# A change to a kernel

A Trainium2 kernel in raw Bass. Each change is traced through the code before it is run; then its result is given, and at the end why.

## The inputs

From the reference program:

~~~python
kernel_name = 'mk_seq_postln_d1_jaxref_r4_98ecc4'
~~~

The reference program's inputs, by name, type and shape:

~~~text
L0_attn_hidden: float32 [8, 512, 512]
L0_attn_time_decay: float32 [512]
L0_attn_time_first: float32 [512]
L0_attn_time_mix_key: float32 [1, 1, 512]
L0_attn_time_mix_value: float32 [1, 1, 512]
L0_attn_time_mix_receptance: float32 [1, 1, 512]
L0_attn_Wk: float32 [512, 512]
L0_attn_Wv: float32 [512, 512]
L0_attn_Wr: float32 [512, 512]
L0_attn_Wo: float32 [512, 512]
L0_ffn_router_w: float32 [8, 512]
L0_ffn_down_w: float32 [8, 16, 512]
L0_ffn_up_w: float32 [8, 512, 16]
~~~

## The kernel

This version passes the check below. Parts that the changes do not touch are left out, as marked.

~~~python
import math
from contextlib import ExitStack
import concourse.bass as bass
from concourse import mybir
F32 = mybir.dt.float32
F32R = mybir.dt.float32r
ALU = mybir.AluOpType
ACT = mybir.ActivationFunctionType
AX = mybir.AxisListType
NB, T, H = 8, 512, 512
C = H // 128
NT = T // 128
E, I = 8, 16
EI = E * I
HD = EI + E
U = NB * C
LAST = NB - 1
NEG = -1e38
EPS = 1e-5
NKT = 2 * C
NRW = 7
CLIP = 22.0
E_CLIP = math.exp(-CLIP)
TABLES = "natural_log_exp_and_others"
def rwkv_moe_postln(nc, x, xt, vec, wk, wv, wr, wo, dr, up, tri, out):
    with ExitStack() as ctx:
        def sb(name, shape, dt=F32):
            return ctx.enter_context(nc.sbuf_tensor(name, shape, dt))
        def bank(name):
            return ctx.enter_context(nc.psum_tensor(name, [128, 512], F32))
        def sem(name):
            return ctx.enter_context(nc.semaphore(name))
        WKH, WKL = sb("WKH", [128, C, H], F32R), sb("WKL", [128, C, H], F32R)
        WVH, WVL = sb("WVH", [128, C, H], F32R), sb("WVL", [128, C, H], F32R)
        WRH, WRL = sb("WRH", [128, C, H], F32R), sb("WRL", [128, C, H], F32R)
        WOH, WOL = sb("WOH", [128, C, H], F32R), sb("WOL", [128, C, H], F32R)
        DR = sb("DR", [128, C, HD])
        IDN = sb("IDN", [128, 128])
        TRI = sb("TRI", [128, E * E])
        VEC = sb("VEC", [128, 5, C])
        CST = sb("CST", [128, 7, C])
        sb("GAP0", [128, 48])
        XT = sb("XT", [128, C, T + 1])
        XN = [sb(f"XN{i}", [128, NT, H]) for i in range(2)]
        D = sb("D", [128, C, T])
        KT = sb("KT", [128, NKT, T])
        KH, KL = sb("KH", [128, C, T], F32R), sb("KL", [128, C, T], F32R)
        VH, VL = sb("VH", [128, C, T], F32R), sb("VL", [128, C, T], F32R)
        RH, RL = sb("RH", [128, C, T], F32R), sb("RL", [128, C, T], F32R)
        M = sb("M", [128, T + 1])
        sb("GAP1", [128, 8])
        EX = sb("EX", [128, 2, T])
        NUM, DEN = sb("NUM", [128, T + 1]), sb("DEN", [128, T + 1])
        NU, DQ = sb("NU", [128, T]), sb("DQ", [128, T])
        JUNK = sb("JUNK", [128, T])
        RW = sb("RW", [128, NRW, T])
        TH, TL = sb("TH", [128, C, 128], F32R), sb("TL", [128, C, 128], F32R)
        HS = [sb(f"HS{i}", [128, NT, HD]) for i in range(2)]
        GS = sb("GS", [128, 3, NT * E])
        GM = sb("GM", [128, 3, NT])
        SUM1, SQ1, LV1, RS1, NM1 = (sb(n + "1", [128, 3 * NT]) for n in ("SUM", "SQ", "LV", "RS", "NM"))
        ST, MV = sb("ST", [128, 7, 6]), sb("MV", [128, 7, 2])
        SQ2, LV2, RS2 = (sb(n + "2", [128, 3 * NT]) for n in ("SQ", "LV", "RS"))
        SUMU, NMU, ZERO = sb("SUMU", [128, 1]), sb("NMU", [128, 1]), sb("ZERO", [128, 1])
        sb("GAP2", [128, 8])
        with ExitStack() as shared:
            X1T, _, AGT, UP = (shared.enter_context(nc.sbuf_tensor(n, d, F32)) for n, d in
                               (("X1T", [128, C, T]), ("GAP3", [128, 16]), ("AGT", [128, T]), ("UP", [128, H])))
        AGL, AGH, _ = sb("AGL", [128, T], F32R), sb("AGH", [128, T], F32R), sb("X1U", [128, 2, T])
        sb("GAP4", [128, 16])
        UPH, UPL = sb("UPH", [128, H], F32R), sb("UPL", [128, H], F32R)
        PK = [bank("PK0"), bank("PK1")]
        PV, PR = bank("PV"), bank("PR")
        PP, PH, PT, PU = bank("PP"), bank("PH"), bank("PT"), bank("PU")
        UPT = KT[:, 1, :]
        TD, NTD, CC, QB = (CST[:, i, :] for i in range(4))
        KEPT = CST[:, 4:7, :]
        def full(b, which, c):
            if b == 0:
                flat = [h[:, :, :].rearrange("p n h -> p (n h)")[:, 0:T] for h in (DR, *HS)]
                return ((RW[:, 2, :], flat[0], JUNK[:, :], KT[:, NKT - 1, :]), [RW[:, 3 + i, :] for i in range(C)],
                        (AGT[:, :], UP[:, :], flat[1], flat[2]))[which][c]
            if which == 2:
                return D[:, c, :]
            return KT[:, (C * (2 * (b - 1) + which) + c) % NKT, :]
        def xn_at(t):
            b, n = divmod(t, NT)
            return XT[:, n, 1:T + 1] if b == LAST else XN[b % 2][:, n, :]
        def col(t):
            b, n = divmod(t, NT)
            i = NT * (2 if b == LAST else b % 2) + n
            return slice(i, i + 1)
        STEPS = [(b, 0, NT) for b in range(LAST)] + [(LAST, 0, NT // 2), (LAST, NT // 2, NT)]
        spare = EX[:, :, :].rearrange("p a t -> p (a t)")
        def step_of(t):
            b, n = divmod(t, NT)
            return b + (b == LAST and n >= NT // 2)
        class Part:
            def __init__(self, k):
# ... lines 100 to 104 left out
                gm = spare[:, 768:780].rearrange("p (i n) -> p i n", i=3) if tail else GM
                own = KT[:, 2:4, :] if k == LAST - 1 else X1T
                s1, s2, pairs = (M, DEN, NUM) if tail else (own[:, 0, :], own[:, 1, :], own[:, 1, :])
                self.s1, self.s2 = (a[:, EI * lo:EI * hi] for a in (s1, s2))
                self.gt, self.eq = (pairs[:, o + E * E * lo:o + E * E * hi] for o in (0, 256))
                self.hs = hs[:, lo:hi, :]
                self.gs = [gs[:, i, E * lo:E * hi] for i in range(3)]
                self.gm = [gm[:, i, lo:hi] for i in range(3)]
                self.agt = (DQ if tail else NU if k == LAST - 1 else AGH)[:, 128 * lo:128 * hi]
                self.turned_at = ((PK[0], PH)[lo // 2] if tail else PP if k == LAST - 1 else PU)[:, 0:128 * (hi - lo)]
            def tiled(self, a):
                return a.rearrange("p (n h) -> p n h", n=self.n)
        PARTS = [Part(k) for k in range(len(STEPS))]
        def tail_bank(t, *banks):
            return banks[t % NT][:, :]
        def projected_at(t):
            if t // NT == LAST:
                return tail_bank(t, PP, PT, PK[0], PH)
            return (PU if t // NT == LAST - 1 and t % 2 else PP)[:, :]
        def turned_at(t):
            return tail_bank(t, PK[1], PV, PK[1], PV) if t // NT == LAST else PT[:, :]
        def x1t_at(t):
            b, n = divmod(t, NT)
            if b == LAST:
                return D[:, :, 128 * n:128 * n + 128]
            if b == 0:
                return AGT[:, :].rearrange("p (c t) -> p c t", c=C)
            return X1T[:, 2 + t % 2, :].rearrange("p (c t) -> p c t", c=C)
        def hidden_at(t):
            return ((PR, PP)[t % 2] if t // NT == LAST else PH)[:, 0:HD]
        def up_at(t):
            if t // NT == LAST:
                return tail_bank(t, PT, PK[0], PK[1], PV)
            if t // NT == LAST - 1:
                return tail_bank(t, PV, PR, PP, PU)
            return tail_bank(t, PU, PT, PK[0], PU) if t // NT == LAST - 2 else PU[:, :]
        MEASURED = [NT * (LAST - 2) + 1, NT * LAST + 2, NT * LAST + 3]
        MEASURED1 = [NT * LAST + 1, NT * LAST + 3]
        FINISHED = [NT * LAST + 2, NT * LAST + 3]
        def normalised(t):
            return t + 1 - sum(m <= t for m in FINISHED)
        def squared(t, measured):
            return t + 1 - sum(m <= t for m in measured)
        def hs_at(t):
            p = PARTS[step_of(t)]
            return p.hs[:, t - p.tiles[0], :]
        FIRST, SPLIT = NT, NT * LAST
        ODD = 3 * C
        def by_pool(n):
            return n - (n >= ODD)
        def rw_at(u):
            b, c = divmod(u, C)
            return 2 * (C - 1) - c if b % 2 else c
        def half_at(b, c):
            return C - 1 - c if b % 2 else c
        def first_mix(which, c):
            return c + 1 + C * which if which == 2 else c + 1 + 2 * which + 2 * (c >= 2)
        def halved(t):
            return min(t, SPLIT) - FIRST
        def sems(names):
            return {n: sem("s_" + n) for n in names.split()}
# ... lines 166 to 171 left out
        SLOTS = range(U)
        def tiles_of(s):
            if s < C:
                return []
            if s < C * LAST:
                return [s - C]
            return list(range(NT * (LAST - 1), NT * LAST))[2 * (s - C * LAST):2 * (s - C * LAST) + 2]
        def batch(b):
            return 0 <= b < NB
        def gated(s):
            if s == U - 1:
                return LAST - 1
            return s // C - 2 if s % C == 1 and batch(s // C - 2) else None
        @block.sync
        def _(eng):
            def load_xt(b, c):
                if b:
                    eng.wait_ge(q["kt"], 3 * C * (b - 1) + 2 * C + c + 1)
                eng.dma_start(XT[:, c, 1:T + 1], xt[b, 128 * c:128 * c + 128, :]).then_inc(q[f"xt{c}"], 16)
            def load_xn(b, n):
                if b == LAST:
                    eng.wait_ge(q["kt"], 3 * C * NB)
                    eng.dma_start(XT[:, n, 1:T + 1], x[b, 128 * n:128 * n + 128, :]).then_inc(q[f"xt{n}"], 16)
                    return
                if b >= 2:
                    eng.wait_ge(q[f"out{n}"], 16 * (b - 1))
                eng.dma_start(XN[b % 2][:, n, :], x[b, 128 * n:128 * n + 128, :])\
                   .then_inc(q[f"x{'nm'[b % 2]}{n}"], 16)
            def store(b, n):
                if NT * b + n == FINISHED[0]:
                    eng.wait_ge(q["fin"], 1)
                else:
                    eng.wait_ge(q["nrm2"], normalised(NT * b + n))
                eng.dma_start(out[b, 128 * n:128 * n + 128, :], xn_at(NT * b + n)).then_inc(q[f"out{n}"], 16)
            def load_w(dst, src, s, lo=0, hi=H):
                eng.dma_start(dst[:, :, lo:hi], src.rearrange("(c p) n -> p c n", p=128)[:, :, lo:hi])\
                   .then_inc(q[s], 16)
# ... lines 209 to 237 left out
            for b in range(1, LAST):
                if b == LAST - 1:
                    eng.wait_ge(q["lo"], by_pool(3 * C * (LAST - 1) + C + 2))
                    eng.dma_start(UPT, up).then_inc(q["upt"], 16)
                if b >= 2:
# ... lines 243 to 246 left out
                        load_xt(b + 2, c)
                for n in range(1, NT if b >= 2 else 0):
                    store(b - 2, n)
                    load_xn(b, n)
            for n in range(NT):
                load_xn(LAST, n)
            for b in range(LAST - 2, LAST):
                for n in range(NT):
                    store(b, n)
            for n in (0, 2, 1):
                store(LAST, n)
            for n in range(NT):
                eng.wait_ge(q[f"out{n}"], 16 * NB)
        @block.tensor
        def _(eng):
            def whole(dst, stage, u, which):
                o = slice(128 * u, 128 * u + 128)
                eng.wait_ge(q[f"ws{which}{min(u, 2)}"], 16)
                for c in range(C):
                    if u == 0:
                        eng.wait_ge(q["kt"], first_mix(which, c))
                    last = eng.matmul(dst[:, :], stage[:, c, o], full(0, which, c), start=(c == 0), stop=(c == C - 1))
                return last
            def split(dst, weights, high, low, u, which, freed):
# ... lines 271 to 277 left out
                for c in range(C):
                    if first:
                        eng.wait_ge(q["hi"], C * (3 * (b - 1) + which) + c + 1)
                    eng.matmul(dst[:, :], wh[:, c, o], high[:, c, :], start=(c == 0), stop=False)
                    eng.matmul(dst[:, :], wl[:, c, o], high[:, c, :], start=False, stop=False)
                    if first and C * (3 * (b - 1) + which) + c + 1 == ODD:
                        eng.wait_ge(q["rl1"], 1)
                    elif first:
                        eng.wait_ge(q["lo"], by_pool(C * (3 * (b - 1) + which) + c + 1))
                    last = eng.matmul(dst[:, :], wh[:, c, o], low[:, c, :], start=False, stop=(c == C - 1))
                    if j == C - 1 and c < C - 1:
                        last.then_inc(q[freed], 1)
                return last
            def key(u):
                if u >= 2:
                    eng.wait_ge(q["num"], u - 1)
                last = split(PK[u % 2], (WKH, WKL), KH, KL, u, 0, "kc") if u >= C else whole(PK[u % 2], X1T, u, 0)
                last.then_inc(q["k"], 1)
            def value(u):
                eng.wait_ge(q["c"], u)
                last = split(PV, (WVH, WVL), VH, VL, u, 1, "vc") if u >= C else whole(PV, XN[0], u, 1)
                last.then_inc(q["v"], 1)
            def rec(u):
                eng.wait_ge(q["rw"], u)
                last = split(PR, (WRH, WRL), RH, RL, u, 2, "rc") if u >= C else whole(PR, XN[1], u, 2)
                last.then_inc(q["r"], 1)
            def by_high(t, chunks, high):
                for c in chunks:
                    eng.matmul(projected_at(t), high(c), WOH[:, c, :], start=(c == 0), stop=False)
                    eng.matmul(projected_at(t), high(c), WOL[:, c, :], start=False, stop=False)
            def by_low(t, chunks, low):
                for c in chunks:
                    last = eng.matmul(projected_at(t), low(c), WOH[:, c, :], start=False, stop=(c == C - 1))
                return last
            def project(t):
# ... lines 313 to 315 left out
                else:
                    eng.wait_ge(q["res"], t - (b == LAST - 1 and n > 0))
                if b == LAST - 1 and n == 1:
                    eng.wait_ge(q["res2"], NT * (LAST - 2))
                if t < FIRST:
                    if n == 0:
# ... lines 322 to 334 left out
            def tokens(t):
                return slice(128 * (t % NT), 128 * (t % NT) + 128)
            def project_high(t):
                n = t % NT
                if n == 0:
                    eng.wait_ge(q["res"], NT * LAST)
                elif n == 1:
                    eng.wait_ge(q["x1t"], NT * LAST)
                elif n == 2:
                    eng.wait_ge(q["num"], U - 1)
                else:
                    eng.wait_ge(q["hc"], NT * LAST)
                eng.wait_ge(q["rh"], C - 1)
                by_high(t, range(C - 1), lambda c: KH[:, c, tokens(t)])
            def project_low(t):
                eng.wait_ge(q["rl7"], C - 1)
                by_low(t, range(C - 1), lambda c: KL[:, c, tokens(t)])
            def project_rest(t):
                eng.wait_ge(q["rh"], C)
                by_high(t, range(C - 1, C), lambda c: KH[:, c, tokens(t)])
                eng.wait_ge(q["rl7"], C)
                by_low(t, range(C - 1, C), lambda c: KL[:, c, tokens(t)]).then_inc(q["wo_"], 1)
            def turn(t):
                b, n = divmod(t, NT)
                if t == 0:
                    eng.wait_ge(q["idn"], 1)
                elif b < LAST:
                    eng.wait_ge(q["x1t"], t)
                elif n == 0:
                    eng.wait_ge(q["num"], U)
                elif n == 1:
                    eng.wait_ge(q["c"], U)
                else:
                    eng.wait_ge(q["x1t"], t - 1)
                eng.wait_ge(q["nrp"], t + 1)
                for c in range(C):
                    last = eng.transpose(turned_at(t)[:, 128 * c:128 * c + 128],
                                         xn_at(t)[:, 128 * c:128 * c + 128], IDN[:, :])
                last.then_inc(q["tr"], 1)
            def hidden(t):
                b, n = divmod(t, NT)
                if t == 0:
                    eng.wait_ge(q["dr"], 16)
                if b == LAST and n == 0:
                    eng.wait_ge(q["rw"], U)
                elif b == LAST and n == 1:
                    eng.wait_ge(q["agc"], LAST)
                elif b == LAST:
                    eng.wait_ge(q["hc"], t - 1)
                elif t:
                    eng.wait_ge(q["hc"], t)
                eng.wait_ge(q["x1t"], t + 1)
                for c in range(C):
                    last = eng.matmul(hidden_at(t), x1t_at(t)[:, c, :], DR[:, c, :],
                                      start=(c == 0), stop=(c == C - 1))
                last.then_inc(q["h"], 1)
            def ffn_turn(k):
                p = PARTS[k]
                eng.wait_ge(q["agd"], k + 1)
                if k > LAST:
                    eng.wait_ge(q["res"], NT * NB)
                elif k == LAST:
                    eng.wait_ge(q["res2"], NT * (LAST - 2) + 3)
                elif k == LAST - 1:
                    eng.wait_ge(q["res"], NT * LAST + 1)
                elif k == LAST - 2:
                    eng.wait_ge(q["res"], NT * LAST)
                else:
                    eng.wait_ge(q["res2"], NT * k)
                for n in range(p.n):
                    o = slice(128 * n, 128 * n + 128)
                    last = eng.transpose(p.turned_at[:, o], p.s2[:, o], IDN[:, :])
                last.then_inc(q["agt"], 1)
            def ffn_up(t):
                b, n = divmod(t, NT)
                k = step_of(t)
                o = 128 * (t - PARTS[k].tiles[0])
                if t == 0:
                    eng.wait_ge(q["uph"], 1)
                    eng.wait_ge(q["upl"], 1)
                eng.wait_ge(q["agc"], k + 1)
                if k < LAST - 1 and o == 0:
                    eng.wait_ge(q["agl"], k + 1)
                if b == LAST and n == 0:
                    eng.wait_ge(q["res2"], NT * (LAST - 2) + 2)
                elif b == LAST and n == NT - 1:
                    eng.wait_ge(q["res2"], NT * (LAST - 1) + 1)
                elif b == LAST - 1 and n == 0:
                    eng.wait_ge(q["x1t"], NT * LAST + 4)
                elif b == LAST - 1 and n < NT - 1:
                    eng.wait_ge(q["hc"], NT * LAST + 2 + n)
                elif b == LAST - 2 and 0 < n < NT - 1:
                    eng.wait_ge(q["res"], NT * LAST + 1 + n)
                elif LAST - 2 <= b < LAST and n:
                    eng.wait_ge(q["res2"], NT * (LAST - 2) + (1 if b == LAST - 2 else NT))
                elif b < LAST:
                    eng.wait_ge(q["res2"], t)
                if k < LAST - 1:
                    eng.matmul(up_at(t), AGH[:, o:o + 128], UPH[:, :], start=True, stop=False)
                    eng.matmul(up_at(t), AGH[:, o:o + 128], UPL[:, :], start=False, stop=False)
                    last = eng.matmul(up_at(t), AGL[:, o:o + 128], UPH[:, :], start=False, stop=True)
                else:
                    eng.wait_ge(q["utc"], 1)
                    last = eng.matmul(up_at(t), PARTS[k].agt[:, o:o + 128], UPT, start=True, stop=True)
                last.then_inc(q["up_"], 1)
# ... lines 440 to 487 left out
            t5, t6, t7 = (NT * (LAST - i) for i in (2, 1, 0))
            hidden(t6 + 3)
            for t in range(t7, t7 + 3):
                project_high(t)
            for t in range(t7, t7 + 3):
                project_low(t)
            for t in range(t7, t7 + 3):
                project_rest(t)
            ffn_up(t5)
            project_high(t7 + 3)
            project_low(t7 + 3)
            project_rest(t7 + 3)
            turn(t7)
            ffn_turn(LAST - 1)
            turn(t7 + 1)
            hidden(t7)
            ffn_up(t5 + 1)
            turn(t7 + 2)
            hidden(t7 + 1)
            ffn_up(t5 + 2)
            turn(t7 + 3)
            hidden(t7 + 2)
            ffn_up(t5 + 3)
            hidden(t7 + 3)
            ffn_up(t6)
            ffn_turn(LAST)
            ffn_up(t6 + 1)
            ffn_up(t6 + 2)
# ... lines 516 to 520 left out
        def _(eng):
            eng.preload_act_table_set(TABLES)
            def act(s, *a, **k):
                eng.activation(*a, **k).then_inc(q[s], 1)
            def decay_gates(u):
                j, w, ex = u % C, PK[u % 2], EX
                eng.wait_ge(q["w"], u + 1)
                if u:
                    eng.wait_ge(q["num"], u)
                    eng.wait_ge(q["bb"], u)
                    eng.wait_ge(q["e"], u)
                if u == 0:
                    eng.wait_ge(q["cc"], 2)
                act("rl", ex[:, 0, :], w[:, :], ACT.Relu, scale=-1.0)
                act("rl", ex[:, 1, :], w[:, :], ACT.Relu, bias=QB[:, j:j + 1], scale=-1.0)
                act("rl", w[:, :], w[:, :], ACT.Relu)
            def decay_exps(u):
                w, ex = PK[u % 2], EX
                eng.wait_ge(q["rl"], 3 * u + 1)
                act("eb", ex[:, 0, :], ex[:, 0, :], ACT.Exp, scale=-1.0)
                eng.wait_ge(q["rl"], 3 * u + 3)
                act("ea", w[:, :], w[:, :], ACT.Exp, scale=-1.0)
                act("eq", ex[:, 1, :], ex[:, 1, :], ACT.Exp, bias=CLIP, scale=-1.0)
            def receptance(u):
                eng.wait_ge(q["r"], u + 1)
                act("rr", PR[:, :], PR[:, :], ACT.Relu, bias=CLIP)
                eng.wait_ge(q["rr"], u + 1)
                act("t", PR[:, :], PR[:, :], ACT.Exp, scale=-1.0)
            def log_g(u):
                eng.wait_ge(q["g"], u + 1)
                act("ln", PR[:, :], PR[:, :], ACT.Ln, scale=math.exp(CLIP))
            def factor(u):
                eng.wait_ge(q["ln"], u + 1)
                act("f", PR[:, :], PR[:, :], ACT.Exp, scale=-1.0)
            def highs(b, which, chunks=range(C)):
                high, done, freed = ((KH, "k", "kc"), (VH, "v", "vc"), (RH, "r", "rc"))[which]
                for c in chunks:
                    eng.wait_ge(q["kt"], C * (3 * b + which) + c + 1)
                    if b > 1 and c < C - 1:
                        eng.wait_ge(q[freed], (C - 1) * (b - 2) + c + 1)
                    elif b > 1:
                        eng.wait_ge(q[done], C * b)
                    act("hi", high[:, c, :], full(b, which, c), ACT.Copy)
            def spread(t):
                if t in MEASURED1:
                    i = MEASURED1.index(t)
                    eng.wait_ge(q["mv1"], i + 1)
                    act("lv1", LV1[:, col(t)], MV[:, 5 + i, 1:2], ACT.Ln, bias=EPS)
                else:
                    eng.wait_ge(q["res"], t + 1)
                    act("sq1", JUNK[:, :], xn_at(t), ACT.Square, bias=SUM1[:, col(t)], scale=-float(H),
                        accum_out=SQ1[:, col(t)])
                    eng.wait_ge(q["sq1"], squared(t, MEASURED1))
                    act("lv1", LV1[:, col(t)], SQ1[:, col(t)], ACT.Ln, bias=EPS, scale=float(H) ** -3)
                eng.wait_ge(q["lv1"], t + 1)
                act("rs1", RS1[:, col(t)], LV1[:, col(t)], ACT.Exp, scale=-0.5)
            def spread2(t, n=1):
                cols = slice(col(t).start, col(t).start + n)
                if t in MEASURED:
                    i = MEASURED.index(t)
                    eng.wait_ge(q["mv2"], i + n)
                    eng.activation(LV2[:, cols], MV[:, i:i + n, 1], ACT.Ln, bias=EPS).then_inc(q["lv2"], n)
                else:
                    for u in range(t, t + n):
                        eng.wait_ge(q["res2"], u + 1)
                        act("sq2", JUNK[:, :] if u == t else KT[:, 0, :], xn_at(u), ACT.Square, accum_out=SQ2[:, col(u)])
                    eng.wait_ge(q["sq2"], squared(t + n - 1, MEASURED))
                    eng.activation(LV2[:, cols], SQ2[:, cols], ACT.Ln, bias=EPS, scale=1.0 / H).then_inc(q["lv2"], n)
                eng.wait_ge(q["lv2"], t + n)
                eng.activation(RS2[:, cols], LV2[:, cols], ACT.Exp, scale=-0.5).then_inc(q["rs2"], n)
            def square2(t, junk):
                eng.wait_ge(q["res2"], t + 1)
                act("sq2", junk, xn_at(t), ACT.Square, accum_out=SQ2[:, col(t)])
            def root2(t, n):
                cols = slice(col(t).start, col(t).start + n)
                eng.wait_ge(q["sq2"], squared(t + n - 1, MEASURED))
                eng.activation(LV2[:, cols], SQ2[:, cols], ACT.Ln, bias=EPS, scale=1.0 / H).then_inc(q["lv2"], n)
                eng.wait_ge(q["lv2"], t + n)
                eng.activation(RS2[:, cols], LV2[:, cols], ACT.Exp, scale=-0.5).then_inc(q["rs2"], n)
            def turned(t):
                eng.wait_ge(q["tr"], t + 1)
                if t == NT * LAST:
                    eng.wait_ge(q["lo"], by_pool(3 * C * LAST))
                elif t == FIRST:
                    eng.wait_ge(q["wol"], 1)
                    eng.wait_ge(q["wol1"], 1)
                elif t and t < FIRST:
                    eng.wait_ge(q["h"], t)
                elif FIRST + 2 <= t < NT * LAST:
                    eng.wait_ge(q["h"], t - 1)
                act("x1t", x1t_at(t), turned_at(t).rearrange("p (c t) -> p c t", c=C), ACT.Copy)
            def halve(t):
                b, n = divmod(t, NT)
                eng.wait_ge(q["rw"], C * (b + 1))
                eng.wait_ge(q["wo_"], t)
                i = NRW - C if b % 2 else 0
                act("th", TH[:, :, :], RW[:, i:i + C, 128 * n:128 * n + 128], ACT.Copy)
            def last_highs(*chunks):
                for c in chunks:
                    eng.wait_ge(q["k"], U)
                    eng.wait_ge(q["rw"], C * LAST + c + 1)
                    act("rh", KH[:, c, :], RW[:, rw_at(C * LAST + c), :], ACT.Copy)
            def hidden_copy(t):
                eng.wait_ge(q["h"], t + 1)
                act("hc", hs_at(t), hidden_at(t), ACT.Copy)
            def ffn_in(k):
                p = PARTS[k]
                eng.wait_ge(q["hc"], p.tiles[-1] + 1)
                eng.wait_ge(q["agd"], min(k, LAST))
                if k < LAST - 1:
                    eng.wait_ge(q["up_"], NT * k)
                elif k == LAST - 1:
                    eng.wait_ge(q["lo"], by_pool(3 * C * LAST))
                act("sa", p.tiled(p.s1), p.hs[:, :, 0:EI], ACT.Relu, bias=CLIP)
                eng.wait_ge(q["gd"], k + 1)
                act("gx", p.gs[0], p.gs[0], ACT.Exp)
                eng.wait_ge(q["sa"], k + 1)
                act("se", p.s1, p.s1, ACT.Exp, scale=-1.0)
                eng.wait_ge(q["se"], k + 1)
                act("sl", p.s1, p.s1, ACT.Ln, bias=1.0, scale=math.exp(CLIP))
                eng.wait_ge(q["sl"], k + 1)
                act("sg", p.s1, p.s1, ACT.Exp, scale=-1.0)
            def ffn_out(k):
                p = PARTS[k]
                eng.wait_ge(q["agt"], k + 1)
                if k < LAST - 1:
                    eng.wait_ge(q["up_"], NT * k)
                elif k == LAST - 1:
                    eng.wait_ge(q["rw"], U)
                act("agc", p.agt, p.turned_at, ACT.Copy)
            eng.wait_ge(q["vec"], 16)
            act("etd", NTD, VEC[:, 0, :], ACT.Exp)
            def high_weights(i):
                stage, high = ((X1T, WKH), (XN[0], WVH), (XN[1], WRH))[i]
                for n in range(3):
                    eng.wait_ge(q[f"ws{i}{n}"], 16)
                act("hw", high[:, :, :], stage[:, :, :], ACT.Copy)
            def shifted(which, c):
                if which == 0:
                    eng.wait_ge(q[f"xt{c}"], 16)
                act("y", full(0, which, c), XT[:, c, 0:T], ACT.Copy, scale=KEPT[:, which, c:c + 1])
# ... lines 662 to 756 left out
                    last_highs(0, 1)
                    ffn_out(b - 2)
            t5, t6, t7 = (NT * (LAST - i) for i in (2, 1, 0))
            last_highs(3)
            ffn_in(LAST - 1)
            spread(t7)
            spread(t7 + 1)
            turned(t7)
            spread(t7 + 2)
            ffn_out(LAST - 1)
            spread2(t5)
            turned(t7 + 1)
            hidden_copy(t7)
            spread(t7 + 3)
            turned(t7 + 2)
            hidden_copy(t7 + 1)
            ffn_in(LAST)
            turned(t7 + 3)
            hidden_copy(t7 + 2)
            spread2(t5 + 1)
            square2(t5 + 2, JUNK[:, :])
            hidden_copy(t7 + 3)
            ffn_in(LAST + 1)
            ffn_out(LAST)
            square2(t5 + 3, KT[:, 0, :])
            root2(t5 + 2, 2)
            ffn_out(LAST + 1)
            spread2(t6, 2)
            spread2(t6 + 2, 2)
            spread2(t7, 2)
            spread2(t7 + 2)
            spread2(t7 + 3)
            eng.wait_ge(q["rs2"], NT * NB)
            act("fina", xn_at(t7 + 3), xn_at(t7 + 3), ACT.Copy, scale=RS2[:, col(t7 + 3)])
            eng.wait_ge(q["fina"], 1)
            eng.dma_start(out[LAST, 128 * 3:128 * 4, :], xn_at(t7 + 3)).then_inc(q["out3"], 16)
        @block.vector
        def _(eng):
            def scan_max(u):
                j = u % C
                eng.wait_ge(q["k"], u + 1)
                eng.wait_ge(q["w"], u)
                eng.tensor_tensor_scan(M[:, 1:T + 1], TD[:, j:j + 1].to_broadcast([128, T]), PK[u % 2][:, :], NEG,
                                       ALU.add, ALU.max).then_inc(q["m"], 1)
            def lead(u):
                j, pk = u % C, PK[u % 2]
                eng.wait_ge(q["m"], u + 1)
                eng.scalar_tensor_tensor(out=pk[:, :], in0=pk[:, :], scalar=NTD[:, j:j + 1],
                                         in1=M[:, 0:T], op0=ALU.add, op1=ALU.subtract).then_inc(q["w"], 1)
            def scan_den(u):
                eng.wait_ge(q["eb"], u + 1)
                eng.wait_ge(q["ea"], u + 1)
                eng.wait_ge(q["e"], u)
                eng.tensor_tensor_scan(DEN[:, 1:T + 1], PK[u % 2][:, :], EX[:, 0, :], 0.0, ALU.mult, ALU.add)\
                   .then_inc(q["den"], 1)
            def value_kept(u):
                b = EX[:, 0, :]
                eng.wait_ge(q["v"], u + 1)
                eng.wait_ge(q["den"], u + 1)
                eng.tensor_tensor(b, b, PV[:, :], ALU.mult).then_inc(q["p"], 1)
            def value_now(u):
                eng.wait_ge(q["eq"], u + 1)
                eng.wait_ge(q["p"], u + 1)
                eng.tensor_tensor(PV[:, :], EX[:, 1, :], PV[:, :], ALU.mult).then_inc(q["bb"], 1)
            def scan_num(u):
                eng.wait_ge(q["p"], u + 1)
                eng.wait_ge(q["c"], u)
                eng.tensor_tensor_scan(NUM[:, 1:T + 1], PK[u % 2][:, :], EX[:, 0, :], 0.0, ALU.mult, ALU.add)\
                   .then_inc(q["num"], 1)
            def numerator(u):
                eng.wait_ge(q["num"], u + 1)
                eng.wait_ge(q["bb"], u + 1)
                eng.wait_ge(q["rw"], u)
                eng.tensor_tensor(NU[:, :], NUM[:, 0:T], PV[:, :], ALU.add).then_inc(q["c"], 1)
            def gate(u):
                eng.wait_ge(q["e"], u + 1)
                eng.wait_ge(q["t"], u + 1)
                eng.scalar_tensor_tensor(out=PR[:, :], in0=PR[:, :], scalar=E_CLIP, in1=DQ[:, :],
                                         op0=ALU.add, op1=ALU.mult).then_inc(q["g"], 1)
            def weigh(u):
                eng.wait_ge(q["f"], u + 1)
                eng.wait_ge(q["c"], u + 1)
                if u >= NRW:
                    over = NT * ((u - NRW) // C + 1)
                    if FIRST < over <= SPLIT:
                        eng.wait_ge(q["tl"], halved(over))
                    else:
                        eng.wait_ge(q["wo_"], over)
                eng.tensor_tensor(RW[:, rw_at(u), :], NU[:, :], PR[:, :], ALU.mult).then_inc(q["rw"], 1)
            def mix(b, which, c):
                eng.wait_ge(q["d"], C * (b - 1) + c + 1)
                if which < 2:
                    i = C * (2 * (b - 1) + which) + c
                    if i >= NKT:
                        eng.wait_ge(q["lo"], by_pool(C * (3 * ((i - NKT) // (2 * C))) + (i - NKT) % (2 * C) + 1))
                if b == 1 and C * which + c == NKT - 1:
                    eng.wait_ge(q["k"], C)
                eng.scalar_tensor_tensor(out=full(b, which, c), in0=D[:, c, :], scalar=VEC[:, 2 + which, c:c + 1],
                                         in1=XT[:, c, 0:T], op0=ALU.mult, op1=ALU.add).then_inc(q["kt"], 1)
            def first_mixes(which, *chunks):
                for c in chunks:
                    eng.wait_ge(q["y"], first_mix(which, c))
                    eng.scalar_tensor_tensor(out=full(0, which, c), in0=XT[:, c, 1:T + 1], scalar=VEC[:, 2 + which, c:c + 1],
                                             in1=full(0, which, c), op0=ALU.mult, op1=ALU.add).then_inc(q["kt"], 1)
            def mixes(b, which, *chunks):
                if batch(b):
                    for c in chunks:
                        mix(b, which, c)
            def residual(t):
                b, n = divmod(t, NT)
                if b == LAST:
                    eng.wait_ge(q[f"xt{n}"], 16 * (NB + 1))
                else:
                    eng.wait_ge(q[f"x{'nm'[b % 2]}{n}"], 16 * (b // 2 + 1))
                eng.wait_ge(q["wo_"], t + 1)
                eng.scalar_tensor_tensor(out=xn_at(t), in0=projected_at(t), scalar=1.0, in1=xn_at(t), op0=ALU.mult,
                                         op1=ALU.add, accum_out=SUM1[:, col(t)]).then_inc(q["res"], 1)
            def residual2(t):
                eng.wait_ge(q["up_"], t + 1)
                eng.tensor_tensor(xn_at(t), up_at(t), xn_at(t), ALU.add).then_inc(q["res2"], 1)
            def moments(t):
                i = MEASURED1.index(t)
                eng.wait_ge(q["res"], t + 1)
                eng.bn_stats(ST[:, 5 + i, :], xn_at(t)).then_inc(q["st1"], 1)
                eng.wait_ge(q["st1"], i + 1)
                eng.bn_aggr(MV[:, 5 + i, :], ST[:, 5 + i, :]).then_inc(q["mv1"], 1)
            def finish(t):
                eng.wait_ge(q["rs2"], t + 1)
                eng.tensor_scalar(xn_at(t), xn_at(t), RS2[:, col(t)], None, ALU.mult).then_inc(q["fin"], 1)
            def moments2(t):
                i = MEASURED.index(t)
                eng.wait_ge(q["res2"], t + 1)
                eng.bn_stats(ST[:, i, :], xn_at(t)).then_inc(q["st2"], 1)
                eng.wait_ge(q["st2"], i + 1)
                eng.bn_aggr(MV[:, i, :], ST[:, i, :]).then_inc(q["mv2"], 1)
            def over(a, n):
                return a.unsqueeze(2).to_broadcast([128, n, E])
            def gate_scores(k):
                p = PARTS[k]
                eng.wait_ge(q["hc"], p.tiles[-1] + 1)
                eng.tensor_reduce(p.gm[0], p.hs[:, :, EI:HD], AX.X, ALU.max).then_inc(q["gm"], 1)
                eng.wait_ge(q["gm"], k + 1)
                eng.tensor_tensor(p.tiled(p.gs[0]), p.hs[:, :, EI:HD], over(p.gm[0], p.n), ALU.subtract)\
                   .then_inc(q["gd"], 1)
            def gate_top(k):
                p = PARTS[k]
                def pick(i):
                    return p.hs[:, :, EI:HD].unsqueeze(i).to_broadcast([128, p.n, E, E])
                gt, eq = (g.rearrange("p (n e f) -> p n e f", n=p.n, e=E) for g in (p.gt, p.eq))
                tri = TRI[:, :].rearrange("p (e f) -> p e f", e=E).unsqueeze(1).to_broadcast([128, p.n, E, E])
                if k == 0:
                    eng.wait_ge(q["tri"], 16)
                if k < LAST:
                    eng.wait_ge(q["agd"], k)
                if k < LAST - 1:
                    eng.wait_ge(q["up_"], NT * k)
                elif k == LAST - 1:
                    eng.wait_ge(q["lo"], by_pool(3 * C * LAST))
                eng.tensor_tensor(eq, pick(2), pick(3), ALU.is_equal).then_inc(q["ge"], 1)
                eng.tensor_tensor(gt, pick(2), pick(3), ALU.is_gt).then_inc(q["gt"], 1)
                eng.wait_ge(q["ge"], k + 1)
                eng.tensor_tensor(eq, eq, tri, ALU.mult).then_inc(q["gq"], 1)
                eng.wait_ge(q["gx"], k + 1)
                eng.tensor_reduce(p.gm[1], p.tiled(p.gs[0]), AX.X, ALU.add).then_inc(q["gs"], 1)
                eng.wait_ge(q["gq"], k + 1)
                eng.wait_ge(q["gt"], k + 1)
                eng.tensor_tensor(p.gt, p.gt, p.eq, ALU.add).then_inc(q["ga"], 1)
                eng.wait_ge(q["gs"], k + 1)
                eng.reciprocal(p.gm[2], p.gm[1]).then_inc(q["gr"], 1)
                eng.wait_ge(q["ga"], k + 1)
                eng.tensor_reduce(p.tiled(p.gs[2]), gt, AX.X, ALU.add).then_inc(q["gk"], 1)
                eng.wait_ge(q["gr"], k + 1)
                eng.tensor_tensor(p.tiled(p.gs[1]), p.tiled(p.gs[0]), over(p.gm[2], p.n), ALU.mult)\
                   .then_inc(q["gw"], 1)
                eng.wait_ge(q["gw"], k + 1)
                eng.wait_ge(q["gk"], k + 1)
                eng.scalar_tensor_tensor(out=p.gs[2], in0=p.gs[2], scalar=2.0, in1=p.gs[1],
                                         op0=ALU.is_lt, op1=ALU.mult).then_inc(q["gg"], 1)
            def gated_low(k):
                eng.wait_ge(q["agc"], k + 1)
                eng.tensor_tensor(AGL[:, :], PARTS[k].turned_at, AGH[:, :].bitcast(F32), ALU.subtract)\
                   .then_inc(q["agl"], 1)
            def silu(k):
                p = PARTS[k]
                eng.wait_ge(q["sg"], k + 1)
                eng.tensor_tensor(p.tiled(p.s1), p.tiled(p.s1), p.hs[:, :, 0:EI], ALU.mult).then_inc(q["sh"], 1)
                eng.wait_ge(q["sh"], k + 1)
                eng.wait_ge(q["gg"], k + 1)
                a, o = (s.rearrange("p (n i) -> p n i", i=I) for s in (p.s1, p.s2))
                eng.tensor_tensor(o, a, p.gs[2].unsqueeze(2).to_broadcast([128, p.n * E, I]), ALU.mult)\
                   .then_inc(q["agd"], 1)
# ... lines 948 to 952 left out
            eng.wait_ge(q["vec"], 16)
            eng.tensor_scalar(KEPT, VEC[:, 2:5, :], -1.0, 1.0, ALU.mult, ALU.add).then_inc(q["om"], 1)
            eng.wait_ge(q["etd"], 1)
            eng.tensor_scalar(TD, NTD, -1.0, None, ALU.mult).then_inc(q["td"], 1)
# ... lines 957 to 960 left out
            def low_weights(lo):
                eng.wait_ge(q["hw"], 1)
                eng.tensor_tensor(WKL[:, lo:lo + 2, :], X1T[:, lo:lo + 2, :], WKH[:, lo:lo + 2, :].bitcast(F32),
                                  ALU.subtract).then_inc(q["lwk"], 1)
# ... lines 965 to 971 left out
            for s in SLOTS:
# ... lines 973 to 978 left out
                if s == C:
                    eng.wait_ge(q["hi"], ODD)
                    eng.tensor_tensor(RL[:, C - 1, :], full(1, 2, C - 1), RH[:, C - 1, :].bitcast(F32), ALU.subtract)\
                       .then_inc(q["rl1"], 1)
# ... lines 983 to 1038 left out
            t5, t6, t7 = (NT * (LAST - i) for i in (2, 1, 0))
            gated_low(LAST - 2)
            gate_top(LAST - 1)
            residual(t7)
            silu(LAST - 1)
            residual(t7 + 1)
            moments(t7 + 1)
            residual(t7 + 2)
            residual2(t5)
            residual(t7 + 3)
            moments(t7 + 3)
            residual2(t5 + 1)
            moments2(t5 + 1)
            gate_scores(LAST)
            residual2(t5 + 2)
            gate_top(LAST)
            silu(LAST)
            residual2(t5 + 3)
            gate_scores(LAST + 1)
            gate_top(LAST + 1)
            silu(LAST + 1)
            for n in range(NT):
                residual2(t6 + n)
            residual2(t7)
            residual2(t7 + 1)
            residual2(t7 + 2)
            moments2(t7 + 2)
            residual2(t7 + 3)
            moments2(t7 + 3)
            finish(t7 + 2)
        @block.gpsimd
        def _(eng):
            def difference(b, c):
                eng.wait_ge(q[f"xt{c}"], 16 * (b + 1))
                if b >= 2:
                    n = 3 * C * (b - 2) + 2 * C + c + 1
                    eng.wait_ge(q["lo"], by_pool(n))
                    if n == ODD:
                        eng.wait_ge(q["rl1"], 1)
                eng.tensor_tensor(D[:, c, :], XT[:, c, 1:T + 1], XT[:, c, 0:T], ALU.subtract).then_inc(q["d"], 1)
            def lows(b, which, chunks=range(C)):
                hi, lo = ((KH, KL), (VH, VL), (RH, RL))[which]
                for c in chunks:
                    if C * (3 * (b - 1) + which) + c + 1 == ODD:
                        continue
                    eng.wait_ge(q["hi"], C * (3 * (b - 1) + which) + c + 1)
                    eng.tensor_tensor(lo[:, c, :], full(b, which, c), hi[:, c, :].bitcast(F32), ALU.subtract)\
                       .then_inc(q["lo"], 1)
            def silu(k):
                p = PARTS[k]
                eng.wait_ge(q["sg"], k + 1)
                eng.tensor_tensor(p.tiled(p.s1), p.tiled(p.s1), p.hs[:, :, 0:EI], ALU.mult).then_inc(q["sh"], 1)
                eng.wait_ge(q["sh"], k + 1)
                eng.wait_ge(q["gg"], k + 1)
                a, o = (s.rearrange("p (n i) -> p n i", i=I) for s in (p.s1, p.s2))
                eng.tensor_tensor(o, a, p.gs[2].unsqueeze(2).to_broadcast([128, p.n * E, I]), ALU.mult)\
                   .then_inc(q["agd"], 1)
            def low_of_tile(t):
                b, n = divmod(t, NT)
                eng.wait_ge(q["th"], halved(t + 1))
                if t > FIRST:
                    eng.wait_ge(q["wo_"], t)
                i = NRW - C if b % 2 else 0
                eng.tensor_tensor(TL[:, :, :], RW[:, i:i + C, 128 * n:128 * n + 128], TH[:, :, :].bitcast(F32),
                                  ALU.subtract).then_inc(q["tl"], 1)
            def last_lows(*chunks):
                for c in chunks:
                    eng.wait_ge(q["rh"], c + 1)
                    eng.tensor_tensor(KL[:, c, :], RW[:, rw_at(C * LAST + c), :], KH[:, c, :].bitcast(F32), ALU.subtract)\
                       .then_inc(q["rl7"], 1)
            def denominator(u):
                eng.wait_ge(q["den"], u + 1)
                eng.wait_ge(q["eq"], u + 1)
                eng.wait_ge(q["g"], u)
                eng.tensor_tensor(DQ[:, :], DEN[:, 0:T], EX[:, 1, :], ALU.add).then_inc(q["e"], 1)
            def normalise(t):
                i = MEASURED1.index(t) if t in MEASURED1 else None
                total, scale = (SUM1[:, col(t)], -1.0 / H) if i is None else (MV[:, 5 + i, 0:1], -1.0)
                eng.wait_ge(q["rs1"], t + 1)
                eng.tensor_scalar(NM1[:, col(t)], total, RS1[:, col(t)], scale, ALU.mult, ALU.mult)\
                   .then_inc(q["nm1"], 1)
                eng.wait_ge(q["nm1"], t + 1)
                eng.tensor_scalar(xn_at(t), xn_at(t), RS1[:, col(t)], NM1[:, col(t)], ALU.mult, ALU.add)\
                   .then_inc(q["nrp"], 1)
            def normalise2(t):
                eng.wait_ge(q["rs2"], t + 1)
                eng.tensor_scalar(xn_at(t), xn_at(t), RS2[:, col(t)], ZERO[:, :], ALU.mult, ALU.add)\
                   .then_inc(q["nrm2"], 1)
# ... lines 1127 to 1132 left out
            def low_weights(i, *blocks):
                stage, high, low, done = ((XN[0], WVH, WVL, "lwv"), (XN[1], WRH, WRL, "lwr"))[i - 1]
                eng.wait_ge(q["hw"], i + 1)
                for j in blocks:
                    o = slice(128 * j, 128 * j + 128)
                    eng.tensor_tensor(low[:, :, o], stage[:, :, o], high[:, :, o].bitcast(F32), ALU.subtract)\
                       .then_inc(q[done], 1)
            for s in SLOTS:
# ... lines 1141 to 1191 left out
                if s == 2 * C:
                    eng.wait_ge(q["upx"], 1)
                    eng.tensor_scalar(NMU[:, :], SUMU[:, :], -1.0 / H, None, ALU.mult).then_inc(q["upm"], 1)
                    eng.wait_ge(q["upm"], 1)
                    eng.tensor_scalar(UP[:, :], UP[:, :], NMU[:, :], None, ALU.add).then_inc(q["upc"], 1)
                if s == 2 * C + 1:
                    eng.wait_ge(q["uph"], 1)
                    eng.tensor_tensor(UPL[:, :], UP[:, :], UPH[:, :].bitcast(F32), ALU.subtract).then_inc(q["upl"], 1)
                if s == U - 3:
                    eng.wait_ge(q["upt"], 16)
                    eng.tensor_scalar(UPT, UPT, NMU[:, :], None, ALU.add).then_inc(q["utc"], 1)
                if s == U - 2:
                    last_lows(0, 1)
            t5, t6, t7 = (NT * (LAST - i) for i in (2, 1, 0))
            last_lows(3)
            for n in range(NT - 1):
                normalise(t7 + n)
            normalise2(t5)
            normalise(t7 + 3)
            for t in range(t5 + 1, NT * NB):
                if t not in FINISHED:
                    normalise2(t)
def kernel(L0_attn_hidden, L0_attn_time_decay, L0_attn_time_first, L0_attn_time_mix_key,
           L0_attn_time_mix_value, L0_attn_time_mix_receptance, L0_attn_Wk, L0_attn_Wv, L0_attn_Wr,
           L0_attn_Wo, L0_ffn_router_w, L0_ffn_down_w, L0_ffn_up_w):
    import numpy as np
    import concourse.bacc as bacc
    from concourse.bass_utils import run_bass_kernel_spmd
# ... lines 1220 to 1237 left out
    args = [nc.dram_tensor("in_" + n, a.shape, mybir.dt.from_np(a.dtype), kind="ExternalInput").ap()
            for n, a in arrays.items()]
    out = nc.dram_tensor("out_0", (NB, T, H), F32, kind="ExternalOutput").ap()
# ... lines 1241 to 1244 left out
~~~

## The check

Each version is built for the chip and then run in the instruction-level simulator with its race detector on. The run must end, and the outputs must be finite and agree with the reference within bounds. A version can fail by a data race, a semaphore race, a deadlock, NaN or inf, wrong values, a read of memory that it has not written, or a refusal by the build. The simulator fills memory that was never written with NaN and refuses most reads of bytes that still belong to an earlier tile.

## Change 1, to the kernel above

~~~diff
--- before.py
+++ after.py
@@ -111,7 +111,7 @@
                 self.gs = [gs[:, i, E * lo:E * hi] for i in range(3)]
                 self.gm = [gm[:, i, lo:hi] for i in range(3)]
                 self.agt = (DQ if tail else NU if k == LAST - 1 else AGH)[:, 128 * lo:128 * hi]
-                self.turned_at = ((PK[0], PH)[lo // 2] if tail else PP if k == LAST - 1 else PU)[:, 0:128 * (hi - lo)]
+                self.turned_at = ((PK[0], PH)[lo // 2] if tail else PT if k == LAST - 1 else PU)[:, 0:128 * (hi - lo)]
             def tiled(self, a):
                 return a.rearrange("p (n h) -> p n h", n=self.n)
         PARTS = [Part(k) for k in range(len(STEPS))]
@@ -137,7 +137,7 @@
                 return tail_bank(t, PT, PK[0], PK[1], PV)
             if t // NT == LAST - 1:
                 return tail_bank(t, PV, PR, PP, PU)
-            return tail_bank(t, PU, PT, PK[0], PU) if t // NT == LAST - 2 else PU[:, :]
+            return tail_bank(t, PU, PP, PK[0], PU) if t // NT == LAST - 2 else PU[:, :]
         MEASURED = [NT * (LAST - 2) + 1, NT * LAST + 2, NT * LAST + 3]
         MEASURED1 = [NT * LAST + 1, NT * LAST + 3]
         FINISHED = [NT * LAST + 2, NT * LAST + 3]
@@ -253,10 +253,12 @@
             for b in range(LAST - 2, LAST):
                 for n in range(NT):
                     store(b, n)
-            for n in (0, 2, 1):
+            for n in (0, 1, 2):
                 store(LAST, n)
+            eng.wait_ge(q["fin"], 2)
+            eng.dma_start(out[LAST, 128 * 3:128 * 4, H // 2:H], xn_at(NT * LAST + 3)[:, H // 2:H]).then_inc(q["out3"], 16)
             for n in range(NT):
-                eng.wait_ge(q[f"out{n}"], 16 * NB)
+                eng.wait_ge(q[f"out{n}"], 16 * (NB + (n == 3)))
         @block.tensor
         def _(eng):
             def whole(dst, stage, u, which):
@@ -378,7 +380,7 @@
                 if b == LAST and n == 0:
                     eng.wait_ge(q["rw"], U)
                 elif b == LAST and n == 1:
-                    eng.wait_ge(q["agc"], LAST)
+                    eng.wait_ge(q["res2"], NT * (LAST - 2) + 2)
                 elif b == LAST:
                     eng.wait_ge(q["hc"], t - 1)
                 elif t:
@@ -396,7 +398,7 @@
                 elif k == LAST:
                     eng.wait_ge(q["res2"], NT * (LAST - 2) + 3)
                 elif k == LAST - 1:
-                    eng.wait_ge(q["res"], NT * LAST + 1)
+                    eng.wait_ge(q["res"], NT * LAST + 2)
                 elif k == LAST - 2:
                     eng.wait_ge(q["res"], NT * LAST)
                 else:
@@ -415,16 +417,16 @@
                 eng.wait_ge(q["agc"], k + 1)
                 if k < LAST - 1 and o == 0:
                     eng.wait_ge(q["agl"], k + 1)
-                if b == LAST and n == 0:
-                    eng.wait_ge(q["res2"], NT * (LAST - 2) + 2)
-                elif b == LAST and n == NT - 1:
+                if b == LAST and n == NT - 1:
                     eng.wait_ge(q["res2"], NT * (LAST - 1) + 1)
                 elif b == LAST - 1 and n == 0:
                     eng.wait_ge(q["x1t"], NT * LAST + 4)
                 elif b == LAST - 1 and n < NT - 1:
                     eng.wait_ge(q["hc"], NT * LAST + 2 + n)
-                elif b == LAST - 2 and 0 < n < NT - 1:
-                    eng.wait_ge(q["res"], NT * LAST + 1 + n)
+                elif b == LAST - 2 and n == 1:
+                    eng.wait_ge(q["res"], NT * LAST + 1)
+                elif b == LAST - 2 and n == 2:
+                    eng.wait_ge(q["res"], NT * LAST + 3)
                 elif LAST - 2 <= b < LAST and n:
                     eng.wait_ge(q["res2"], NT * (LAST - 2) + (1 if b == LAST - 2 else NT))
                 elif b < LAST:
@@ -494,6 +496,7 @@
             for t in range(t7, t7 + 3):
                 project_rest(t)
             ffn_up(t5)
+            ffn_up(t5 + 1)
             project_high(t7 + 3)
             project_low(t7 + 3)
             project_rest(t7 + 3)
@@ -501,9 +504,8 @@
             ffn_turn(LAST - 1)
             turn(t7 + 1)
             hidden(t7)
-            ffn_up(t5 + 1)
+            hidden(t7 + 1)
             turn(t7 + 2)
-            hidden(t7 + 1)
             ffn_up(t5 + 2)
             turn(t7 + 3)
             hidden(t7 + 2)
@@ -763,16 +765,16 @@
             spread(t7 + 1)
             turned(t7)
             spread(t7 + 2)
-            ffn_out(LAST - 1)
-            spread2(t5)
             turned(t7 + 1)
+            spread(t7 + 3)
             hidden_copy(t7)
-            spread(t7 + 3)
+            hidden_copy(t7 + 1)
             turned(t7 + 2)
-            hidden_copy(t7 + 1)
             ffn_in(LAST)
             turned(t7 + 3)
             hidden_copy(t7 + 2)
+            ffn_out(LAST - 1)
+            spread2(t5)
             spread2(t5 + 1)
             square2(t5 + 2, JUNK[:, :])
             hidden_copy(t7 + 3)
@@ -787,9 +789,9 @@
             spread2(t7 + 2)
             spread2(t7 + 3)
             eng.wait_ge(q["rs2"], NT * NB)
-            act("fina", xn_at(t7 + 3), xn_at(t7 + 3), ACT.Copy, scale=RS2[:, col(t7 + 3)])
+            act("fina", xn_at(t7 + 3)[:, 0:H // 2], xn_at(t7 + 3)[:, 0:H // 2], ACT.Copy, scale=RS2[:, col(t7 + 3)])
             eng.wait_ge(q["fina"], 1)
-            eng.dma_start(out[LAST, 128 * 3:128 * 4, :], xn_at(t7 + 3)).then_inc(q["out3"], 16)
+            eng.dma_start(out[LAST, 128 * 3:128 * 4, 0:H // 2], xn_at(t7 + 3)[:, 0:H // 2]).then_inc(q["out3"], 16)
         @block.vector
         def _(eng):
             def scan_max(u):
@@ -880,9 +882,9 @@
                 eng.bn_stats(ST[:, 5 + i, :], xn_at(t)).then_inc(q["st1"], 1)
                 eng.wait_ge(q["st1"], i + 1)
                 eng.bn_aggr(MV[:, 5 + i, :], ST[:, 5 + i, :]).then_inc(q["mv1"], 1)
-            def finish(t):
+            def finish(t, lo):
                 eng.wait_ge(q["rs2"], t + 1)
-                eng.tensor_scalar(xn_at(t), xn_at(t), RS2[:, col(t)], None, ALU.mult).then_inc(q["fin"], 1)
+                eng.tensor_scalar(xn_at(t)[:, lo:H], xn_at(t)[:, lo:H], RS2[:, col(t)], None, ALU.mult).then_inc(q["fin"], 1)
             def moments2(t):
                 i = MEASURED.index(t)
                 eng.wait_ge(q["res2"], t + 1)
@@ -1045,13 +1047,13 @@
             moments(t7 + 1)
             residual(t7 + 2)
             residual2(t5)
+            residual2(t5 + 1)
             residual(t7 + 3)
             moments(t7 + 3)
-            residual2(t5 + 1)
             moments2(t5 + 1)
             gate_scores(LAST)
+            gate_top(LAST)
             residual2(t5 + 2)
-            gate_top(LAST)
             silu(LAST)
             residual2(t5 + 3)
             gate_scores(LAST + 1)
@@ -1065,7 +1067,8 @@
             moments2(t7 + 2)
             residual2(t7 + 3)
             moments2(t7 + 3)
-            finish(t7 + 2)
+            finish(t7 + 2, 0)
+            finish(t7 + 3, H // 2)
         @block.gpsimd
         def _(eng):
             def difference(b, c):
@@ -1206,8 +1209,8 @@
             last_lows(3)
             for n in range(NT - 1):
                 normalise(t7 + n)
+            normalise(t7 + 3)
             normalise2(t5)
-            normalise(t7 + 3)
             for t in range(t5 + 1, NT * NB):
                 if t not in FINISHED:
                     normalise2(t)
~~~

### Trace

1. The diff, in order, with t5=20, t6=24, t7=28, U=32.
 - `Part.turned_at`: part 6 moves from PP to PT.
 - `up_at`: tile 21 moves from PT to PP.
 - sync tail: stores in order 0,1,2; a half store of tile 31 after `fin`>=2; the last `out3` wait becomes 16*9.
 - `hidden(29)`: waits `res2`>=22 instead of `agc`>=7.
 - `ffn_turn(6)`: `res`>=30 instead of 29.
 - `ffn_up`: the wait for tile 28 is dropped; tile 21 waits `res`>=29, tile 22 `res`>=31.
 - tensor order: `ffn_up(21)` goes before projection 31, `hidden(29)` before `turn(30)`.
 - scalar order: `ffn_out(6)` and `spread2(20)` go after `hidden_copy(30)`; `spread(31)`, `hidden_copy(28)` and `hidden_copy(29)` go earlier.
 - `fina` and its DMA: columns 0:256 only.
 - `finish(t, lo)`: takes a start column; called for 30 (all) and 31 (256:512).
 - vector order: `residual2(21)` before `residual(31)`, `gate_top(7)` before `residual2(22)`.
 - gpsimd order: `normalise(31)` before `normalise2(20)`.

2. Life of PP. `projected_at(28)` is PP and `residual(28)` reads it, raising `res` to 29. `ffn_up(21)` waits `res`>=29 and writes PP. `residual2(21)` reads it, giving `res2`=22. `hidden(29)` waits `res2`>=22 and writes PP[0:136]; `hidden_copy(29)` gives `hc`=30; `hidden(31)` waits `hc`>=30; `ffn_up(26)` waits `hc`>=28+2+2=32. Does a part-6 transpose still need PP? It is now in PT, so replacing `agc`>=7 loses nothing. Every bank user is separated by a completed read.

3. Life of PT. `project_high(29)` waits `x1t`>=28, so `turned(27)` has read PT. `residual(29)` gives `res`=30; `ffn_turn(6)` waits exactly 30, so the change from 29 is needed and present. `ffn_out(6)` reads PT and gives `agc`=7. The next writer is `ffn_up(28)`, whose own wait was dropped. Can it start while `ffn_out(6)` reads? Tile 28 is in step 7, so it waits `agc`>=8; `ffn_out(6)` precedes `ffn_out(7)` on the scalar queue, both increment `agc`, and the Trainium skill gives ScalarE as strict FIFO. `agc`=8 covers both. The dropped `res2`>=22 guarded tile 21 in PT, which no longer lives there.

4. Other banks.
 - PK[0]: projection 30, `res`=31; `ffn_up(22)` waits 31; `ffn_turn(7)` waits `res2`>=23; `ffn_up(29)` has `agc`>=8.
 - PU: part 5's transpose is read by `ffn_out(5)` and `gated_low(5)`; `ffn_up(20)` waits `agc`>=6 and `agl`>=6; `ffn_up(23)` falls to the branch `res2`>=21; `ffn_up(27)` to `res2`>=24.
 - PR: `hidden(28)` waits `rw`>=32, `hidden(30)` `hc`>=29, `ffn_up(25)` `hc`>=31.
 - PK[1] and PV: `turn(30)` `x1t`>=29, `turn(31)` `x1t`>=30, `ffn_up(24)` `x1t`>=32.
 - PH: projection 31 waits `hc`>=28.
 The whole-bank rule of the skill's PSUM page (two engines on one bank and quadrant collide, disjoint columns too) is met, since every handover above is a semaphore wait.

5. Does `hidden_copy(28)`, now ahead of `ffn_out(6)`, overwrite gate or hidden data that `silu(6)` still reads? The lines choosing `hs` and `gs` are left out. Whichever buffer is meant, `hidden_copy(28)` waits `h`>=29, and `hidden(28)` is issued after `ffn_turn(6)`, which waits `agd`>=7, the last increment of `silu(6)`. `hidden(28)` also waits `rw`>=32, after the last EX, M, DEN and NUM uses of the recurrence. `ffn_in(7)` repeats `agd`>=7. That closes the reuse in either placement.

6. Scratch of the moved scalar work. JUNK is written by `spread(30)`, which then waits for its `sq1`; `spread2(20)` writes JUNK later and waits `sq2`; `square2(22, JUNK)` follows that wait. `spread(31)` is in `MEASURED1` and uses MV, not JUNK. `ffn_out(6)` writes NU, last read by `weigh(31)`, and waits `rw`>=32. No overlap appears.

7. Deadlock, walked jointly. Tensor: `ffn_up(20)`, then `ffn_up(21)` needing `res`=29, whose projection is already issued. Vector: `residual` 28, `silu(6)`, `residual` 29, 30, `residual2(20)`, `residual2(21)` needing `up_`=22, already reachable before projection 31; then `residual(31)`, `moments(31)`. Scalar: `spread(28)`, `spread(29)` (`mv1`=1), `turned(28)`, `spread(30)`, `turned(29)` needing `turn(29)`, behind `ffn_turn(6)` (`agd`=7, `res`=30): reachable, since `silu(6)` needs only `ffn_in(6)`. `spread(31)` needs `mv1`=2, reachable. Gpsimd `normalise(31)` then has `rs1`=32.

8. Continuing: `hidden_copy(28)` and `(29)` need `hidden(28)` and `hidden(29)`; the latter needs `x1t`=30 and `res2`=22, both produced. `turned(30)` needs `turn(30)`, fine. `ffn_in(7)` needs `gd`=8: `gate_scores(7)` needs `hc`=30, already copied. `gate_top(7)` needs `gx`=8 from the same `ffn_in(7)`. `turned(31)` needs `turn(31)` behind `ffn_up(22)`, which needs `res`=31. `hidden_copy(30)` needs `hidden(30)`, with `x1t`=31. `ffn_up(23)` needs `res2`=21, `hidden(31)` `x1t`=32, and `ffn_up(24)` `agc`=7, supplied by `ffn_out(6)` with `agt`=7. `square2(22)` needs `residual2(22)`, after `gate_top(7)`. `ffn_in(8)` needs `gd`=9, after `silu(7)` (`sg`=8) and `residual2(23)` (`up_`=24). `ffn_out(7)` needs `ffn_turn(7)` (`agd`=8, `res2`=23). No cycle arises; lines 516 to 520 of the tensor tail are left out and unchanged.

9. The final tile. `fina` writes XT[:,3] columns 1:257 after `rs2`>=32; `finish(31, 256)` writes 257:513 after `rs2`>=32. `spread2(31)` reads MV only, and `bn_stats` on tile 31 finished before `mv2` allowed `rs2`. The writes are disjoint and together cover 512 columns. Operands are fp32 SBUF slices with a [128,1] scalar, legal for both engines. The scalar DMA stores 0:256 after `fina`, the sync DMA 256:512 after `fin`>=2.

10. Counts. `fin`: 1 from tile 30, 2 from tile 31, both in vector FIFO order, so `store(LAST,2)` at `fin`>=1 cannot be met by tile 31. `nrm2` for tiles 28 and 29 is 29 and 30; ascending store order suits. `out3`: seven stores plus two halves give 9*16=144, equal to the last wait. Can two DMAs in flight fill each other's share? The skill's DMA page warns of that for partial counts; 144 is the total, so every increment is needed. Earlier `out3` waits reach at most 80, satisfied before the tail, with `load_xn(6,3)` issued long before.

11. Weighing: no fault survives. The riskiest access is `ffn_up(28)` writing PT with its own wait gone, closed by `eng.wait_ge(q["agc"], k + 1)` at 8. Next is the split last tile, closed by `fin`>=2 and 144. The forecast is a pass, with a small reserve for the left-out `hs`/`gs` lines.

Verdict before the run: it passes the check (chance of passing: 91 in 100).

### Result

The version passed the check. It also gave the right result on a Trainium2 chip.

## Why change 1 passed

A near version deadlocked:

~~~text
DeadlockException: Deadlock detected!
simulate(): machine quiescent with 34 timeline(s) still parked — deadlock:
  core 0 I-231: parked on SemWait { wait: SyncWait { sync_type: semaphore, id: 217, ant_name: Some("s_nrm2"), wait_mode: sem_ge_imm, wait_value: Some(21), wait_reg: None }, receive_overhead_ns: 0 }
  core 0 I-2616: parked on SemWait { wait: SyncWait { sync_type: semaphore, id: 185, ant_name: Some("s_nrp"), wait_mode: sem_ge_imm, wait_value: Some(32), wait_reg: None }, receive_overhead_ns: 29 }
[cut]
~~~

From that version to this one:

~~~diff
--- before.py
+++ after.py
@@ -1210,6 +1210,6 @@
             for n in range(NT - 1):
                 normalise(t7 + n)
+            normalise(t7 + 3)
             normalise2(t5)
-            normalise(t7 + 3)
             for t in range(t5 + 1, NT * NB):
                 if t not in FINISHED:
~~~

The riskiest spot is the order of the last Pool calls. Change 1 moves `spread2(t5)` on the scalar queue behind `turned(t7 + 3)`, so `rs2` reaches 21 only after tile 31 has been turned. That copy waits for `tr` at 32; `turn(t7 + 3)` waits for `nrp` at 32; and `nrp` reaches 32 only through `normalise(t7 + 3)` on gpsimd. `normalise(t7 + 3)` must therefore not stand behind `normalise2(t5)`, which waits for `rs2` at 21.

The near version keeps `normalise2(t5)` first and closes the cycle: `normalise2(20)`, `spread2(20)`, `turned(31)`, `turn(31)`, `normalise(31)`, and back. Its message fits. I-2616, parked on `s_nrp` at 32, is likely the tensor wait of `turn(31)`. I-231, parked on `s_nrm2` at 21, is likely the sync wait of `store(5, 0)`, a victim. The rest of the message is cut.

In the kernel before change 1 the same Pool order was safe, because `spread2(t5)` stood before `turned(t7 + 1)`. The moved line `normalise(t7 + 3)` restores progress: its own waits need `rs1` and `nm1` at 32, and `spread(t7 + 3)` needs nothing from tile 20's second normalisation. The deciding rule comes from the code: each engine passes its waits in program order, so no awaited increment may sit behind a wait that depends on it.

The trace in hindsight. The forecast was right. Steps 7 and 8 decided it by walking the tensor, vector and scalar queues; step 7's "Gpsimd `normalise(31)` then has `rs1`=32" touches the line that matters. Neither step says that `normalise2(20)` in front of it would close a cycle through `spread2(20)` and `turned(31)`, and step 11 ranks PT and the split tile as riskiest instead.

Step 7 is false in "`silu(6)` needs only `ffn_in(6)`": it also waits for `gg` at 7, which `gate_top(6)` raises on the vector queue before it. The conclusion stands.

Step 5 rests partly on the left-out `hs` and `gs` lines; the pass settles that doubt for the simulator, and the correct chip result agrees.

To carry over. When a late step is moved behind another tile's turn on one engine, follow the increments it delays to every other queue, and check that no wait on them stands in front of work which that turn needs.
